# A change to a kernel

A Trainium2 kernel in Tile. Each change is traced through the code before it is run; then its result is given, and at the end why.

## The inputs

From the reference program:

~~~python
kernel_name = 'mk_seq_preln_d2_jaxref_r8_4ccac1'
~~~

The reference program's inputs, by name, type and shape:

~~~text
L0_attn_x: float32 [4, 1024, 128]
L0_attn_cpe1_w: float32 [128, 1, 3]
L0_attn_cpe1_b: float32 [128]
L0_attn_norm1_g: float32 [128]
L0_attn_norm1_b: float32 [128]
L0_attn_in_w: float32 [128, 128]
L0_attn_in_b: float32 [128]
L0_attn_actp_w: float32 [128, 128]
L0_attn_actp_b: float32 [128]
L0_attn_dwc_w: float32 [128, 1, 3]
L0_attn_dwc_b: float32 [128]
L0_attn_qk_w: float32 [128, 256]
L0_attn_qk_b: float32 [256]
L0_attn_lepe_w: float32 [128, 1, 3]
L0_attn_lepe_b: float32 [128]
L0_attn_out_w: float32 [128, 128]
L0_attn_out_b: float32 [128]
L0_attn_cpe2_w: float32 [128, 1, 3]
L0_attn_cpe2_b: float32 [128]
L0_attn_norm2_g: float32 [128]
L0_attn_norm2_b: float32 [128]
L0_attn_fc1_w: float32 [128, 512]
L0_attn_fc1_b: float32 [512]
L0_attn_fc2_w: float32 [512, 128]
L0_attn_fc2_b: float32 [128]
L0_ffn_centroids: float32 [64, 128]
L0_ffn_expert_biases: float32 [64]
L0_ffn_Ws_up: float32 [128, 64]
L0_ffn_Ws_down: float32 [64, 128]
L0_ffn_W_up: float32 [64, 128, 64]
L0_ffn_W_down: float32 [64, 64, 128]
L1_attn_Wq: float32 [128, 128]
L1_attn_Wk: float32 [128, 128]
L1_attn_Wv: float32 [128, 128]
L1_attn_Wo: float32 [128, 128]
L1_attn_bo: float32 [128]
L1_ffn_centroids: float32 [8, 128]
L1_ffn_ln_g: float32 [128]
L1_ffn_ln_b: float32 [128]
L1_ffn_w1: float32 [8, 128, 512]
L1_ffn_b1: float32 [8, 512]
L1_ffn_w2: float32 [8, 512, 128]
L1_ffn_b2: float32 [8, 128]
~~~

## The kernel

This version passes the check below. Parts that the changes do not touch are left out, as marked.

~~~python
from contextlib import ExitStack
import numpy as np
import ml_dtypes
import concourse.bacc as _bacc
import concourse.bass as bass
import concourse.tile as _tile
from concourse import mybir
from concourse.bass_utils import run_bass_kernel_spmd as _run
F32 = mybir.dt.float32
BF = mybir.dt.bfloat16
U32 = mybir.dt.uint32
AF = mybir.ActivationFunctionType
ALU = mybir.AluOpType
AX = mybir.AxisListType
PSUM = bass.MemoryType.PSUM
B, N, C, H, HD = 4, 1024, 128, 16, 8
T = B * N
NT = N // 128
EPS = 1e-5
NEG = -1e30
ECOLS = 8192
POLY = (-0.037, 0.481, -2.3, 4.917, -1.791)
VEC = ["cpe1_0", "cpe1_1", "cpe1_2", "cpe1_b", "dwc_0", "dwc_1", "dwc_2", "dwc_b",
# ... lines 24 to 26 left out
VI = {k: i for i, k in enumerate(VEC)}
WM = {}
# ... lines 29 to 33 left out
WMN = _o
ROWS = ["k_b", "fc2_b", "bo"] + [f"b2_{e}" for e in range(8)]
class Alloc:
    def __init__(self, pool):
        self.pool = pool
        self.n = 0
    def __call__(self, shape, dt=F32, tag=None, bufs=None):
        self.n += 1
        kw = {} if bufs is None else {"bufs": bufs}
        return self.pool.tile(list(shape), dt, tag=tag or f"u{self.n}", name=f"{tag or 'u'}_{self.n}", **kw)
class K:
    def __init__(self, tc, a, ctx):
        self.tc, self.a, self.nc = tc, a, tc.nc
        self.sb = Alloc(ctx.enter_context(tc.tile_pool(name="sb", bufs=1)))
        self.ps = Alloc(ctx.enter_context(tc.tile_pool(name="ps", bufs=1, space=PSUM)))
        self.dr = Alloc(ctx.enter_context(tc.tile_pool(name="dr", bufs=1, space=bass.MemoryType.DRAM)))
    def consts(self):
        nc, sb, a = self.nc, self.sb, self.a
        self.xv = a["x"].rearrange("(t p) c -> p t c", p=128)
        self.X = {}
# ... lines 54 to 57 left out
        self.rows = sb([128, 3 * C], F32, tag="rows")
        D = nc.sync.dma_start
        D(out=self.ident, in_=a["ident"])
        D(out=self.vec, in_=a["vec"])
        nq = WM["Wq"][0]
        D(out=self.wm[:, :nq], in_=a["wm"][:, :nq])
        D(out=self.rows, in_=a["rows"][0:3].rearrange("r c -> (r c)").partition_broadcast(128))
        self.rope = sb([128, 2, 128], F32, tag="rope")
        D(out=self.rope, in_=a["rope"])
        self.hm = sb([128, 128 + 16], F32, tag="hm")
        D(out=self.hm, in_=a["hm"])
        D(out=self.wm[:, nq:], in_=a["wm"][:, nq:])
        self.identb = sb([128, 128], BF, tag="identb")
        D(out=self.identb, in_=a["identb"])
        self.masks = sb([128, 2, 128], BF, tag="masks")
        D(out=self.masks, in_=a["masks"])
        self.eb = sb([128, 64], F32, tag="eb")
        D(out=self.eb, in_=a["eb"].partition_broadcast(128))
        self.wsd = sb([64, 128], F32, tag="wsd")
        D(out=self.wsd, in_=a["wsd"])
# ... lines 78 to 92 left out
    def att_consts(self):
        nc = self.nc
        one = self.E[0:3, :N // 2].bitcast(BF)
        nc.gpsimd.memset(one, 1.0)
        for t in self.va:
            nc.gpsimd.memset(t[:, :, :, 8:9], 1.0)
        for t in self.qst + self.q2st:
            nc.gpsimd.memset(t, 0.0)
        for r in range(2):
            nc.gpsimd.memset(self.kst[r * 64 + 32:r * 64 + 64], 0.0)
            nc.sync.dma_start(out=self.kst[r * 64 + 48:r * 64 + 51], in_=one.unsqueeze(1).broadcast_to([3, 8, N]))
    def load_x(self, b):
        self.X[b] = self.sb([128, NT, C], F32, tag="X", bufs=3)
        self.nc.sync.dma_start(out=self.X[b], in_=self.xv[:, b * NT:(b + 1) * NT])
    def v(self, name):
        return self.vec[:, VI[name]:VI[name] + 1]
    def w(self, name, lo=0, n=None):
        o, m = WM[name]
        return self.wm[:, o + lo:o + lo + (n or m)]
    def row(self, name):
        i = ROWS.index(name)
        return self.rows[:, i * C:(i + 1) * C]
    def ln_stats(self, src, n, tag):
        nc = self.nc
        st = self.sb([128, n, 6], F32, tag=tag + "st", bufs=2)
        mv = self.sb([128, n, 2], F32, tag=tag + "mv", bufs=2)
        for i in range(n):
            nc.vector.bn_stats(st[:, i], src[i])
            nc.vector.bn_aggr(mv[:, i], st[:, i])
        rs = self.sb([128, n], F32, tag=tag + "rs", bufs=2)
        nc.gpsimd.tensor_scalar(rs, mv[:, :, 1], EPS, None, op0=ALU.add)
        nc.gpsimd.tensor_tensor(rs, rs, self.mhalf[:, :n], op=ALU.pow)
        return mv, rs
    def norm_T(self, src, n, tag, evac):
        nc = self.nc
        mv, rs = self.ln_stats(src, n, tag)
        for i0 in range(0, n, 4):
            p = self.ps([128, 512], F32, tag="mm", bufs=2)
            for i in range(i0, i0 + 4):
                y = self.sb([128, 128], F32, tag="lny", bufs=3)
                nc.vector.tensor_scalar(y, src[i], mv[:, i, 0:1], rs[:, i:i + 1], op0=ALU.subtract, op1=ALU.mult)
                nc.tensor.transpose(p[:, (i - i0) * 128:(i - i0 + 1) * 128], y, self.ident)
            evac(p, i0)
    def conv(self, out, src, name, scale=None, bias=None, lo=0, n=N):
        nc = self.nc
        o = out[:, lo:lo + n]
        s1 = scale if scale is not None else self.v(name + "_1")
        if bias is None:
            nc.vector.tensor_scalar(o, src[:, 1 + lo:1 + lo + n], s1, None, op0=ALU.mult)
        else:
            nc.vector.tensor_scalar(o, src[:, 1 + lo:1 + lo + n], s1, bias, op0=ALU.mult, op1=ALU.add)
        nc.vector.scalar_tensor_tensor(o, src[:, lo:lo + n], self.v(name + "_0"), o, op0=ALU.mult, op1=ALU.add)
        nc.vector.scalar_tensor_tensor(o, src[:, 2 + lo:2 + lo + n], self.v(name + "_2"), o, op0=ALU.mult, op1=ALU.add)
    def padded(self, tag):
        t = self.sb([128, N + 2], F32, tag=tag)
        self.nc.gpsimd.memset(t[:, 0:1], 0.0)
        self.nc.gpsimd.memset(t[:, N + 1:N + 2], 0.0)
        return t
    SETS = {"A": "natural_log_exp_and_others", "B": "exp_and_others", "G": "gelu_and_others", "T": "gelu_apprx_tanh_and_others"}
    def after(self, later, earlier):
        self.tc.add_manual_dep(later, earlier.name, mybir.DependencyInfo(mybir.DependencyClass.NoSync, mybir.DependencyReason.DATA),
                               reason="activation table order")
    def table(self, t):
        if self.tab == t:
            return
        p = self.nc.scalar.preload_act_table_set(self.SETS[t]).ins
        for i in self.bound + (self.exps_open if t in "GT" else []):
            self.after(p, i)
        if t in "GT":
            self.exps_open = []
        if self.pre is not None:
            self.after(p, self.pre)
        self.bound = []
        if self.tab in (None, "G"):
            self.pre_e = p
        self.tab, self.pre = t, p
    def act(self, kind, *args, **kw):
        i = self.nc.scalar.activation(*args, **kw).ins
        if kind == "E":
            assert self.tab in ("A", "B")
            self.exps_open.append(i)
            self.after(i, self.pre_e)
        else:
            assert self.tab == kind, (self.tab, kind)
            self.bound.append(i)
            self.after(i, self.pre)
    def mm(self, shape=(128, 512), dt=F32):
        return self.ps(list(shape), dt, tag="mm", bufs=2)
    def silu(self, out, u, u_sc, bias, t):
        nc = self.nc
        self.act('B', t, u, AF.Tanh, bias=u_sc, scale=0.5)
        nc.vector.tensor_scalar(out, u, bias, 0.5, op0=ALU.add, op1=ALU.mult)
        nc.vector.scalar_tensor_tensor(out, t, 1.0, out, op0=ALU.add, op1=ALU.mult)
    def mlla(self, b):
        nc, sb = self.nc, self.sb
        mm = self.mm
        V = nc.vector
        halves = ((0, 512), (512, 512))
        yield "A", 1
        X = self.X[b]
# ... lines 193 to 197 left out
        x1 = sb([128, N], F32, tag="x1")
# ... lines 199 to 212 left out
        for lo, n in halves:
# ... lines 214 to 217 left out
        for lo, n in halves:
# ... lines 219 to 221 left out
            t = sb([128, 512], F32, tag="el", bufs=2)
# ... lines 223 to 227 left out
        for lo, n in halves:
            yield "B", 1
            t = sb([128, 512], F32, tag="el", bufs=2)
# ... lines 231 to 250 left out
            e = sb([128, 512], F32, tag="el", bufs=2)
# ... lines 252 to 271 left out
        for lo, n in halves:
# ... lines 273 to 275 left out
            e = sb([128, 512], F32, tag="el", bufs=2)
# ... lines 277 to 291 left out
        at = sb([128, N], F32, tag="vt")
        for h, (lo, n) in enumerate(halves):
# ... lines 294 to 307 left out
        for lo, n in halves:
# ... lines 309 to 313 left out
        x3 = sb([128, N], F32, tag="x1")
# ... lines 315 to 329 left out
        for h, (lo, n) in enumerate(halves):
# ... lines 331 to 344 left out
    def router(self, b, c):
        nc, sb = self.nc, self.sb
        V = nc.vector
        yield "A", 1
        X = self.X[b]
# ... lines 350 to 360 left out
        V.tensor_tensor(bi, ap, self.eb.unsqueeze(1).broadcast_to([128, 4, 64]), op=ALU.add)
        self.act('E', sg, ap, AF.Exp, scale=-1.0)
        V.tensor_scalar(sg, sg, 1.0, None, op0=ALU.add)
# ... lines 364 to 368 left out
        V.tensor_tensor(rp, rp, bi, op=ALU.not_equal)
        V.tensor_tensor(sg, sg, rp, op=ALU.mult)
        sm = sb([128, 4], F32, tag="r_sm")
        V.tensor_reduce(sm, sg, axis=AX.X, op=ALU.add)
        V.tensor_scalar(sm, sm, 1e-8, None, op0=ALU.add)
        V.reciprocal(sm, sm)
        V.scalar_tensor_tensor(sg, sg, 0.5, sm.unsqueeze(2).broadcast_to([128, 4, 64]), op0=ALU.mult, op1=ALU.mult)
        yield "A", 1
        tp = self.mm((64, 512))
        for i in range(4):
            nc.tensor.transpose(tp[:, i * 128:(i + 1) * 128], sg[:, i], self.ident)
        cw = sb([64, 512], F32, tag="el", bufs=2)
# ... lines 381 to 383 left out
    def experts(self, b, c):
        nc, sb, ps = self.nc, self.sb, self.ps
        cwd = self.cwd[c]
        wr = hd = None
        for p in range(33):
            yield "B", 2
            if p == 0:
                xf = self.xf[c]
                acc = ps([128, 512], F32, tag="acc")
                if b == 0:
                    E = self.E
# ... lines 395 to 401 left out
                    cwr = [sb([128, N], F32, tag=t) for t in ("x1", "act", "kt")]
# ... lines 403 to 416 left out
            t = sb([128, 512], F32, tag="el", bufs=2) if b else sb([128, 1024], F32, tag="L", bufs=2)[:, :512]
# ... lines 418 to 427 left out
        y = sb([128, 512], F32, tag="el", bufs=2)
# ... lines 429 to 434 left out
    def moe(self, b):
        self.xf = {}
        yield from self.router(b, 0)
        yield from self.router(b, 1)
        yield from self.experts(b, 0)
        yield from self.experts(b, 1)
        self.ready = b
    def side(self):
        for b in range(1, B):
            yield from self.moe(b)
            if b + 1 < B:
                self.load_x(b + 1)
                yield from self.mlla(b + 1)
    def parts(self, x, key, lo, n):
        nc, sb = self.nc, self.sb
        G = nc.gpsimd
# ... lines 451 to 458 left out
        for c, pt, m in runs:
            src = p[:, :m, :n] if pt is None else p[:, pt:pt + 1, :n].broadcast_to([128, m, n])
            nc.sync.dma_start(out=o[:, c:c + m], in_=src)
    def stack(self, dst, key, lo, n):
        v = self.scr[key].rearrange("(t r d) c n -> r (d c) t n", t=8, r=2)
        for r in range(2):
            d = dst[r * 64:r * 64 + 48]
            self.nc.sync.dma_start(out=d if key == "k" else d[:, :, r], in_=v[r, :, :, lo:lo + n])
    def att_proj(self, b):
        nc, sb = self.nc, self.sb
        X = self.X[b]
        self.qf = sb([128, N], F32, tag="qf")
        for h in range(2):
            lo = h * 512
            xa = sb([128, 512], F32, tag="xa", bufs=2)
            self.norm_T([X[:, h * 4 + i] for i in range(4)], 4, "ln", lambda p, i0: nc.scalar.copy(xa, p))
            p = self.mm()
            nc.tensor.matmul(p, lhsT=self.w("Wk"), rhs=xa, start=True, stop=True)
            kf = sb([128, 512], F32, tag="kf")
            nc.scalar.mul(kf, p, float(1.0 / np.sqrt(HD)))
            self.parts(kf, "k", lo, 512)
            p = self.mm()
            nc.tensor.matmul(p, lhsT=self.w("Wq"), rhs=xa, start=True, stop=True)
            nc.scalar.copy(self.qf[:, lo:lo + 512], p)
            self.parts(self.qf[:, lo:lo + 512], "q", lo, 512)
            p = self.mm((128, 4, H, 8))
            for i in range(4):
                nc.tensor.matmul(p[:, i].rearrange("p h d -> p (h d)"), lhsT=xa[:, i * 128:(i + 1) * 128],
                                 rhs=self.w("Wv"), start=True, stop=True)
            nc.vector.tensor_copy(self.va[b % 2][:, h * 4:h * 4 + 4, :, 0:8], p)
    def fill(self, ib, hp, off):
        nc, ps = self.nc, self.ps
        n = 128 * (ib + 1)
        qs = self.qst[ib // 2 % 2]
        qsl = slice(ib % 2 * 128, ib % 2 * 128 + 128)
        if n <= 512:
            t = ps([128, 2, 512], F32, tag="big", bufs=2)
            S = [t[:, 0, :n], t[:, 1, :n]]
        else:
            S = [ps([128, 1024], F32, tag="big", bufs=2)[:, :n] for _ in range(2)]
# ... lines 499 to 506 left out
        for r in range(2):
            h = 2 * hp + r
            nc.vector.tensor_scalar(self.E[:, off + r * n:off + (r + 1) * n], S[r], 1.0, None, op0=ALU.mult, op1=ALU.max,
                                    accum_out=st["m"][:, h:h + 1])
        nc.gpsimd.tensor_scalar(st["nm"][:, 2 * hp:2 * hp + 2], st["m"][:, 2 * hp:2 * hp + 2], -1.0, 0.0, op0=ALU.mult, op1=ALU.add)
    def exps(self, ib, hp, off):
        n = 128 * (ib + 1)
        st = self.st[ib]
        for r in range(2):
            h = 2 * hp + r
            e = self.E[:, off + r * n:off + (r + 1) * n]
            self.act('E', e, e, AF.Exp, bias=st["nm"][:, h:h + 1], accum_out=st["Z"][:, h:h + 1])
        self.nc.gpsimd.tensor_scalar(st["Zs"][:, 2 * hp:2 * hp + 2], st["Z"][:, 2 * hp:2 * hp + 2], 1e-9, 0.0, op0=ALU.mult, op1=ALU.add)
    def lns(self, ib, hp, off):
        n = 128 * (ib + 1)
        st = self.st[ib]
        for r in range(2):
            h = 2 * hp + r
            e = self.E[:, off + r * n:off + (r + 1) * n]
            L = self.sb([128, 1024], F32, tag="L", bufs=2)[:, :n]
            self.act('A', L, e, AF.Ln, bias=st["Zs"][:, h:h + 1])
            self.nc.vector.tensor_tensor_reduce(L, e, L, 1.0, 0.0, op0=ALU.mult, op1=ALU.add, accum_out=st["A"][:, h:h + 1])
    def stats(self, ib):
        self.st[ib] = {k: self.sb([128, H], F32, tag="st" + k, bufs=3) for k in ("m", "nm", "Z", "Zs", "A")}
    def entropy(self, ib):
        nc, sb = self.nc, self.sb
        st = self.st[ib]
        V, G = nc.vector, nc.gpsimd
        isl = slice(ib * 128, ib * 128 + 128)
        rz, Hh, pl, be = (sb([128, H], F32, tag=f"s{i}", bufs=2) for i in range(4))
        V.reciprocal(rz, st["Z"])
        self.act('A', Hh, st["Z"], AF.Ln)
        V.tensor_tensor(rz, st["A"], rz, op=ALU.mult)
        V.tensor_tensor(Hh, Hh, rz, op=ALU.subtract)
        V.tensor_scalar(pl, Hh, POLY[0], POLY[1], op0=ALU.mult, op1=ALU.add)
        V.tensor_tensor(pl, pl, Hh, op=ALU.mult)
        V.scalar_tensor_tensor(pl, pl, POLY[2], Hh, op0=ALU.add, op1=ALU.mult)
        V.scalar_tensor_tensor(pl, pl, POLY[3], Hh, op0=ALU.add, op1=ALU.mult)
        V.tensor_scalar(be, Hh, 0.5, None, op0=ALU.is_gt)
        V.scalar_tensor_tensor(pl, pl, POLY[4], be, op0=ALU.add, op1=ALU.mult)
        V.tensor_scalar(be, pl, 1.0, None, op0=ALU.max)
        bmb = sb([128, 2, 3, 8], BF, tag="s5", bufs=2)
        r0 = sb([128, 2, 8], F32, tag="s6", bufs=2)
        G.tensor_tensor(r0, be.rearrange("p (t r) -> p r t", r=2), st["nm"].rearrange("p (t r) -> p r t", r=2), op=ALU.mult)
        G.tensor_copy(bmb[:, :, 0], r0)
        G.tensor_tensor(r0, r0, bmb[:, :, 0], op=ALU.subtract)
        G.tensor_copy(bmb[:, :, 1], r0)
        G.tensor_tensor(bmb[:, :, 2], r0, bmb[:, :, 1], op=ALU.subtract)
        pb = self.big()
        tp = pb[:48, 512:576].bitcast(BF)
        nc.tensor.transpose(tp, bmb.rearrange("p r a t -> p (r a t)"), self.identb)
        ts = sb([48, 128], BF, tag="s7", bufs=2)
        V.tensor_copy(ts, tp)
        nc.sync.dma_start(out=self.bms.rearrange("r a t n -> (r a t) n")[:, isl], in_=ts)
        bb = sb([128, H, 8], F32, tag="s8")
        G.tensor_copy(bb, be.unsqueeze(2).broadcast_to([128, H, 8]))
        bp = pb[:, :128]
        nc.tensor.transpose(bp, bb.rearrange("p h d -> p (h d)"), self.ident)
        q2 = sb([128, 128], F32, tag="s8")
        V.tensor_tensor(q2, self.qf[:, isl], bp, op=ALU.mult)
        self.parts(q2, "Q", ib * 128, 128)
        if ib % 2 == 0:
            qt = ib // 2
            d = self.q2st[qt % 2]
            self.stack(d, "Q", qt * 256, 256)
            for r in range(2):
                nc.sync.dma_start(out=d[r * 64 + 48:r * 64 + 51, :, r], in_=self.bms[r, :, :, qt * 256:qt * 256 + 256])
    def p2(self, b, qt, g, jb):
        nc, sb, ps = self.nc, self.sb, self.ps
        nj = 2 * qt + 2
        if jb == 0:
            if g == 0:
                self.ots = sb([128, 4, 256], F32, tag="ots")
            self.ot = ps([128, 256], F32, tag="ot")
            nc.tensor.matmul(self.ot, lhsT=self.masks[0:1, 1, :], rhs=self.masks[0:1].rearrange("p a n -> p (a n)"), start=True, stop=False)
        ot = self.ot
        i0 = max(0, 128 * jb - 256 * qt)
        diag = jb >= 2 * qt
        q2 = self.q2st[qt % 2]
        S = ps([128, 2, 2, 256], F32, tag="big", bufs=2)
# ... lines 587 to 591 left out
        if diag:
            for r in range(2):
                nc.tensor.matmul(S[:, r, :, i0:i0 + 128], lhsT=self.identb,
                                 rhs=self.masks[:, 1:2].broadcast_to([128, 2, 128]), start=False, stop=True)
        pt = sb([128, 1024], F32, tag="PT", bufs=2).rearrange("p (r k n) -> p r k n", r=2, k=2)
        self.act('E', pt[:, :, :, i0:], S[:, :, :, i0:], AF.Exp)
        for k in range(2):
            for r in range(2):
                hq = 2 * k + r
                nc.tensor.matmul(ot[hq * 32:hq * 32 + 9, i0:], lhsT=self.va[b % 2][:, jb, 4 * g + hq],
                                 rhs=pt[:, r, k, i0:], start=False, stop=(jb == nj - 1))
        if jb == nj - 1:
            nc.vector.tensor_copy(self.ots[:, g], ot)
            if g == 3:
                self.p2_out(b, qt)
    def big(self):
        return self.ps([128, 1024], F32, tag="big", bufs=2)
    def p2_out(self, b, qt):
        nc, sb = self.nc, self.sb
        tm = self.big().rearrange("p (i g h d) -> p i g h d", i=2, g=4, h=4)
        for i in range(2):
            for g in range(4):
                nc.tensor.transpose(tm[:, i, g].rearrange("p h d -> p (h d)"), self.ots[:, g, i * 128:i * 128 + 128], self.ident)
        rz = sb([128, 2, 16, 1], F32, tag="rz")
        tv = tm.rearrange("p i g h d -> p i (g h) d")
        nc.vector.reciprocal(rz, tv[:, :, :, 8:9])
        on = sb([128, 2, 16, 8], F32, tag="on")
        nc.vector.tensor_tensor(on, tv[:, :, :, 0:8], rz.broadcast_to([128, 2, 16, 8]), op=ALU.mult)
        p = self.big()
        for i in range(2):
            nc.tensor.transpose(p[:, i * 128:i * 128 + 128], on[:, i].rearrange("p h d -> p (h d)"), self.ident)
        onT = sb([128, 256], F32, tag="on")
        nc.scalar.copy(onT, p[:, :256])
        p = self.big()
        for i in range(2):
            nc.tensor.matmul(p[:, i * 128:i * 128 + 128], lhsT=onT[:, i * 128:i * 128 + 128], rhs=self.w("Wo"), start=True, stop=True)
        xs = self.X[b][:, qt * 2:qt * 2 + 2]
        nc.vector.tensor_tensor(xs, xs, p[:, :256].rearrange("p (i c) -> p i c", i=2), op=ALU.add)
    def dump(self, b):
        self.nc.sync.dma_start(out=self.a["out"].rearrange("(t p) c -> p t c", p=128)[:, b * NT:(b + 1) * NT], in_=self.X[b])
    def tail_setup(self):
        self.base = self.dr([T, 2 * C], F32, tag="base")
        self.sc = self.sb([128, 8, T // 128], F32, tag="sc")
    def tail_consts(self):
        nc, sb = self.nc, self.sb
        D = nc.sync.dma_start
        self.tri = sb([128, 128], BF, tag="r1s")
        D(out=self.tri, in_=self.a["tri"])
        self.oneb = sb([128, 128], BF, tag="z")
        nc.gpsimd.memset(self.oneb, 1.0)
        self.b2r = sb([128, 8, C], F32, tag="kt")
        D(out=self.b2r, in_=self.a["rows"][3:11].partition_broadcast(128))
        self.cst = sb([128, 6, 15], F32, tag="hm")
        D(out=self.cst, in_=self.a["cst"].rearrange("a b -> (a b)").partition_broadcast(128).rearrange("p (a b) -> p a b", a=6))
        self.iob = sb([128, 128 + 4], BF, tag="rope")
        D(out=self.iob, in_=self.a["iob"].partition_broadcast(128))
        self.tp = sb([128, 32, 2], BF, tag="rows")
        D(out=self.tp, in_=self.a["tp"])
    def tail_pre(self, b):
        nc, sb = self.nc, self.sb
        X = self.X[b]
        for h in range(2):
            t0 = b * NT + h * 4
            bt = sb([128, 4, 256], F32, tag="L", bufs=2)
            mv, rs = self.ln_stats([X[:, h * 4 + i] for i in range(4)], 4, "ln")
            for i in range(4):
                nc.vector.tensor_scalar(bt[:, i, :128], X[:, h * 4 + i], mv[:, i, 0:1], rs[:, i:i + 1], op0=ALU.subtract, op1=ALU.mult)
            mv, rs = self.ln_stats([bt[:, i, :128] for i in range(4)], 4, "ln")
            p = self.big()
            for i in range(4):
                n0 = bt[:, i, 128:]
                nc.vector.tensor_scalar(n0, bt[:, i, :128], mv[:, i, 0:1], rs[:, i:i + 1], op0=ALU.subtract, op1=ALU.mult)
                nc.tensor.transpose(p[:, i * 128:(i + 1) * 128], n0, self.ident)
            nc.gpsimd.tensor_tensor(bt[:, :, :128], bt[:, :, :128], X[:, h * 4:h * 4 + 4], op=ALU.add)
            nc.sync.dma_start(out=self.base.rearrange("(t p) c -> p t c", p=128)[:, t0:t0 + 4], in_=bt)
            nT = sb([128, 512], F32, tag="xa", bufs=2)
            nc.vector.tensor_scalar(nT, p[:, :512], self.v("lng"), self.v("lnb"), op0=ALU.mult, op1=ALU.add)
            s = p[:, 512:544].rearrange("p (t e) -> p t e", t=4)
            for i in range(4):
                nc.tensor.matmul(s[:, i], lhsT=nT[:, i * 128:(i + 1) * 128], rhs=self.w("cent2"), start=True, stop=True)
            nc.vector.tensor_copy(self.sc[:, :, t0:t0 + 4], s.rearrange("p t e -> p e t"))
    def tail(self):
        nc, sb, ps = self.nc, self.sb, self.ps
        V = nc.vector
        nt = T // 128
        self.tail_consts()
        sc = self.sc
        mm2 = sb([128, 16], F32, tag="t_mm")
        V.tensor_reduce(mm2[:, :8], sc, axis=AX.X, op=ALU.max)
        V.tensor_reduce(mm2[:, 8:], sc, axis=AX.X, op=ALU.min)
        V.tensor_scalar(mm2[:, 8:], mm2[:, 8:], -1.0, None, op0=ALU.mult)
        p = ps([16, 128], F32, tag="mm", bufs=2)
        nc.tensor.transpose(p, mm2, self.ident)
        m1 = sb([16, 1], F32, tag="t_m1")
        V.tensor_reduce(m1, p, axis=AX.X, op=ALU.max)
        dg = sb([16, 16 + 128], F32, tag="t_dg")
        V.tensor_scalar(dg[:, :16], self.ident[:16, :16], m1, None, op0=ALU.mult)
        V.memset(dg[:, 16:], 1.0)
        p = ps([128, 16], F32, tag="mm", bufs=2)
        nc.tensor.matmul(p, lhsT=dg[:, 16:], rhs=dg[:, :16], start=True, stop=True)
        V.tensor_copy(mm2, p)
        rg = sb([128, 8], F32, tag="t_rg")
        V.tensor_tensor(rg, mm2[:, :8], mm2[:, 8:], op=ALU.add)
        V.tensor_scalar(rg, rg, 1e-30, None, op0=ALU.max)
        V.reciprocal(rg, rg)
        V.tensor_scalar(rg, rg, float(2 ** 24 - 128), None, op0=ALU.mult)
        V.tensor_tensor(sc, sc, mm2[:, 8:].unsqueeze(2).broadcast_to([128, 8, nt]), op=ALU.add)
        V.tensor_tensor(sc, sc, rg.unsqueeze(2).broadcast_to([128, 8, nt]), op=ALU.mult)
        ki = sb([128, 8, nt], mybir.dt.int32, tag="on")
        V.tensor_scalar(ki, sc, 32.0, None, op0=ALU.add)
        V.tensor_copy(sc, ki)
        tk = sb([128, nt], F32, tag="t_tk")
        V.memset(tk, 0.0)
        yield
        for e in range(8):
            sel = sb([128, nt], BF, tag="t_sel", bufs=2)
            if e < 7:
                ke = sb([128, nt], F32, tag="t_ke", bufs=2)
                V.scalar_tensor_tensor(ke, tk, -float(2 ** 26), sc[:, e], op0=ALU.mult, op1=ALU.add)
                b = sb([128, 1], F32, tag="t_b", bufs=2)
                V.memset(b, 0.0)
                for j in range(6):
                    step = float(16 ** (5 - j))
                    cm = sb([128, 2048], BF, tag="PT", bufs=2)[:, :15 * nt].rearrange("p (a t) -> p a t", a=15)
                    V.scalar_tensor_tensor(cm, ke.unsqueeze(1).broadcast_to([128, 15, nt]), b,
                                           self.cst[:, j].unsqueeze(2).broadcast_to([128, 15, nt]), op0=ALU.subtract, op1=ALU.is_ge)
                    cn = sb([128, 15], BF, tag="t_cn", bufs=2)
                    with nc.allow_low_precision("counts up to 32"):
                        V.tensor_reduce(cn, cm, axis=AX.X, op=ALU.add)
                    p = ps([128, 15], F32, tag="mm", bufs=2)
                    nc.tensor.matmul(p, lhsT=self.oneb, rhs=cn, start=True, stop=True)
                    m = sb([128, 16], F32, tag="t_m", bufs=2)
                    V.tensor_scalar(m[:, :15], p, 512.0, 0.0, op0=ALU.is_ge, op1=ALU.add, accum_out=m[:, 15:16])
                    b2 = sb([128, 1], F32, tag="t_b", bufs=2)
                    V.scalar_tensor_tensor(b2, m[:, 15:16], step, b, op0=ALU.mult, op1=ALU.add)
                    b = b2
                    yield
                gt = sb([128, nt], BF, tag="t_gt", bufs=2)
                eq = sb([128, nt], BF, tag="t_eq", bufs=2)
                cg = sb([128, 1], F32, tag="t_cg", bufs=2)
                V.tensor_scalar(eq, ke, b, None, op0=ALU.is_equal)
                V.tensor_scalar(gt, ke, b, 0.0, op0=ALU.is_gt, op1=ALU.add, accum_out=cg)
                ex = sb([128, nt], F32, tag="t_ex", bufs=2)
                exb = sb([128, nt], BF, tag="t_exb", bufs=2)
                V.tensor_tensor_scan(ex, eq, eq, 0.0, op0=ALU.add, op1=ALU.bypass)
                V.scalar_tensor_tensor(exb, ex, cg, eq, op0=ALU.add, op1=ALU.subtract)
                p = ps([128, nt], F32, tag="mm", bufs=2)
                nc.tensor.matmul(p, lhsT=self.tri, rhs=eq, start=True, stop=False)
                nc.tensor.matmul(p, lhsT=self.oneb, rhs=exb, start=False, stop=True)
                V.scalar_tensor_tensor(eq, p, 512.0, eq, op0=ALU.is_lt, op1=ALU.mult)
                V.tensor_tensor(sel, eq, gt, op=ALU.add)
                V.tensor_tensor(tk, tk, sel, op=ALU.add)
            else:
                V.tensor_scalar(sel, tk, -1.0, 1.0, op0=ALU.mult, op1=ALU.add)
            yield
            ex = sb([128, nt], F32, tag="t_ex", bufs=2)
            exb = sb([128, nt], BF, tag="t_exb", bufs=2)
            V.tensor_tensor_scan(ex, sel, sel, 0.0, op0=ALU.add, op1=ALU.bypass)
            V.tensor_tensor(exb, ex, sel, op=ALU.subtract)
            p = ps([128, nt], F32, tag="mm", bufs=2)
            nc.tensor.matmul(p, lhsT=self.tri, rhs=sel, start=True, stop=False)
            nc.tensor.matmul(p, lhsT=self.oneb, rhs=exb, start=False, stop=True)
            pos = sb([128, nt], F32, tag="t_pos", bufs=2)
            r = sb([128, nt], F32, tag="t_r", bufs=2)
            q = sb([128, nt], F32, tag="t_q", bufs=2)
            V.tensor_copy(pos, p)
            V.tensor_scalar(r, pos, 128.0, None, op0=ALU.is_ge)
            V.scalar_tensor_tensor(r, pos, 256.0, r, op0=ALU.is_ge, op1=ALU.add)
            V.scalar_tensor_tensor(r, pos, 384.0, r, op0=ALU.is_ge, op1=ALU.add)
            V.scalar_tensor_tensor(q, r, -128.0, pos, op0=ALU.mult, op1=ALU.add)
            rh = sb([128, nt, 4], BF, tag="t_rh", bufs=2)
            V.tensor_tensor(rh, r.unsqueeze(2).broadcast_to([128, nt, 4]), self.iob[:, 128:].unsqueeze(1).broadcast_to([128, nt, 4]), op=ALU.is_equal)
            V.tensor_tensor(rh, rh, sel.unsqueeze(2).broadcast_to([128, nt, 4]), op=ALU.mult)
            vv = sb([128, nt, 2, 4], BF, tag="t_vv", bufs=2)
            for i in range(2):
                V.tensor_tensor(vv[:, :, i], rh, self.tp[:, :, i].unsqueeze(2).broadcast_to([128, nt, 4]), op=ALU.mult)
            p = ps([128, 8], F32, tag="mm", bufs=2)
            for t in range(nt):
                oh = sb([128, 128], BF, tag="lny", bufs=3)
                V.tensor_scalar(oh, self.iob[:, :128], q[:, t:t + 1], None, op0=ALU.is_equal)
                nc.tensor.matmul(p, lhsT=oh, rhs=vv[:, t].rearrange("p a b -> p (a b)"), start=(t == 0), stop=(t == nt - 1))
            lo = sb([128, 4], F32, tag="t_lo", bufs=2)
            V.tensor_copy(lo, p[:, 4:8])
            ix = sb([128, 4], U32, tag="t_ix", bufs=2)
            V.scalar_tensor_tensor(ix, p[:, 0:4], 128.0, lo, op0=ALU.mult, op1=ALU.add)
            yield
            wt = sb([128, N + 2], F32, tag=("padA", "padB")[e % 2])
            w1, w2 = wt[:, :512], wt[:, 512:1024]
            nc.sync.dma_start(out=w1, in_=self.a["w1"][e])
            nc.sync.dma_start(out=w2, in_=self.a["w2"][e])
            g = sb([128, 4, 2 * C], F32, tag="x1")
            for i in range(4):
                nc.gpsimd.indirect_dma_start(out=g[:, i], out_offset=None, in_=self.base,
                                             in_offset=bass.IndirectOffsetOnAxis(ap=ix[:, i:i + 1], axis=0))
            p = ps([128, 512], F32, tag="mm", bufs=2)
            for i in range(4):
                nc.tensor.transpose(p[:, i * 128:(i + 1) * 128], g[:, i, C:], self.ident)
            nT = sb([128, 512], F32, tag="tm", bufs=2)
            V.tensor_scalar(nT, p, self.v("lng"), self.v("lnb"), op0=ALU.mult, op1=ALU.add)
            V.tensor_tensor(g[:, :, :C], g[:, :, :C], self.b2r[:, e].unsqueeze(1).broadcast_to([128, 4, C]), op=ALU.add)
            hd = sb([128, 4, 512], F32, tag="hd")
            for c in range(4):
                p = ps([128, 512], F32, tag="mm", bufs=2)
                nc.tensor.matmul(p, lhsT=w1[:, c * 128:(c + 1) * 128], rhs=nT, start=True, stop=True)
                self.act('T', hd[:, c], p, AF.Gelu_apprx_tanh, bias=self.v(f"b1_{e * 4 + c}"))
                yield
            p = ps([128, 4, 128], F32, tag="mm", bufs=2)
            for i in range(4):
                for c in range(4):
                    nc.tensor.matmul(p[:, i], lhsT=hd[:, c, i * 128:(i + 1) * 128], rhs=w2[:, c * 128:(c + 1) * 128],
                                     start=(c == 0), stop=(c == 3))
            o = sb([128, 4, C], F32, tag="act")
            V.tensor_tensor(o, g[:, :, :C], p, op=ALU.add)
            for i in range(4):
                nc.gpsimd.indirect_dma_start(out=self.a["out"], out_offset=bass.IndirectOffsetOnAxis(ap=ix[:, i:i + 1], axis=0),
                                             in_=o[:, i], in_offset=None)
            yield
class Side:
    def __init__(self, gen):
        self.g = gen
        self.next = next(gen, None)
        self.done = 0.0
    def step(self):
        c = self.next[1]
        self.next = next(self.g, None)
        self.done += c
        return c
    @property
    def kind(self):
        return self.next[0] if self.next else None
SIDE_TOTAL = (206.0, 206.0, 150.0, 0.0)
def build(tc, a, upto=4):
    with ExitStack() as ctx:
# ... lines 825 to 833 left out
        while pro.kind:
            table("G" if pro.kind == "G" else "B")
            pro.step()
        k.load_x(1)
        s0, s1 = Side(k.moe(0)), Side(k.mlla(1))
        while s0.kind or s1.kind:
            p = s1 if s1.kind and (not s0.kind or s1.done * 2.2 < s0.done - 6) else s0
            table("G" if p.kind == "G" else "B")
            p.step()
        k.att_consts()
        if upto == 4:
            k.tail_setup()
        side = Side(k.side())
        def side_run(budget, kinds="AB"):
            while budget > 0 and side.kind and side.kind in kinds:
                if side.kind in "BG":
                    table(side.kind)
                budget -= side.step()
            return budget
        def drain(b):
            while k.ready < b and side.kind:
                if side.kind in "BG" or k.tab == "G":
                    table("G" if side.kind == "G" else "B")
                side.step()
        p2q, fresh = [], []
        k.st = {}
        first = True
        for b in range(B):
            drain(b)
            side.done = 0.0
            k.att_proj(b)
            k.stack(k.qst[(NT // 2 - 1) % 2], "q", N - 256, 256)
            for u in p2q + fresh:
                k.p2(*u)
            p2q, fresh = [], []
            k.stack(k.kst, "k", 0, N)
            for i in range(NT):
                nc.gpsimd.tensor_tensor(k.X[b][:, i], k.X[b][:, i], k.row("bo"), op=ALU.add)
            chunks, cur, off = [], [], 0
            for ib in range(NT - 1, -1, -1):
# ... lines 874 to 882 left out
            for ci, ch in enumerate(chunks):
# ... lines 884 to 890 left out
                S = max(len(take), 12)
# ... lines 892 to 895 left out
                for s in range(S):
                    f = (s + 1) / S
                    while fi < len(ch) and fi < len(ch) * min(1.0, 1.25 * f + 0.1):
                        ib, hp, off = ch[fi]
                        if ib // 2 == loaded and ib % 2 and hp == 0 and loaded:
                            loaded -= 1
                            k.stack(k.qst[loaded % 2], "q", loaded * 256, 256)
                        if hp == 0:
                            k.stats(ib)
# ... lines 905 to 932 left out
            if upto == 3 and b:
                k.dump(b - 1)
        for u in p2q + fresh:
            k.p2(*u)
        if upto == 3:
            k.dump(B - 1)
            return
        k.tail_pre(B - 1)
        table("T")
        for _ in k.tail():
            pass
def pack(d):
    f = np.float32
    g = lambda n: np.asarray(d[n])
    m = lambda n: g("L0_attn_" + n)
    o = {}
    o["x"] = g("L0_attn_x").reshape(T, C)
    cols = {}
    for nm in ("cpe1", "dwc", "lepe", "cpe2"):
        for t in range(3):
            cols[f"{nm}_{t}"] = m(nm + "_w")[:, 0, t]
        cols[nm + "_b"] = m(nm + "_b")
    cols.update(n1g=m("norm1_g"), n1b=m("norm1_b"), n2g=m("norm2_g"), n2b=m("norm2_b"), in_b=m("in_b"), actp_b=m("actp_b"),
                q_b=m("qk_b")[:C], out_b=m("out_b"))
    cols.update(lng=g("L1_ffn_ln_g"), lnb=g("L1_ffn_ln_b"))
    for e in range(8):
        for c in range(4):
            cols[f"b1_{e * 4 + c}"] = g("L1_ffn_b1")[e, c * 128:(c + 1) * 128]
    for c in range(4):
        cols[f"fc1_b{c}"] = m("fc1_b")[c * 128:(c + 1) * 128]
    o["vec"] = np.stack([cols[k] for k in VEC], axis=1)
    ws = dict(actp=m("actp_w"), q=m("qk_w")[:, :C], k=m("qk_w")[:, C:], out=m("out_w"), fc1=m("fc1_w"),
              fc2=m("fc2_w").reshape(4, 128, C).transpose(1, 0, 2).reshape(128, 512),
              Wq=g("L1_attn_Wq").T, Wk=g("L1_attn_Wk").T, Wv=g("L1_attn_Wv").T, Wo=g("L1_attn_Wo").T,
              cent=g("L0_ffn_centroids").T, Wsu=g("L0_ffn_Ws_up"), cent2=g("L1_ffn_centroids").T)
    ws["in"] = m("in_w")
    o["wm"] = np.concatenate([ws[k] for k in WM], axis=1)
    o["rows"] = np.concatenate([np.stack([m("qk_b")[C:], m("fc2_b"), g("L1_attn_bo")]), g("L1_ffn_b2")])
    o["ident"] = np.eye(128, dtype=f)
    o["identb"] = np.eye(128, dtype=ml_dtypes.bfloat16)
    i = np.arange(128)
    mk = np.zeros((128, 2, 128), f)
    mk[:, 0] = np.where(i[None, :] > i[:, None], NEG, 0)
    mk[:, 1] = np.where(i[:, None] > i[None, :], NEG, 0)
    o["masks"] = mk.astype(ml_dtypes.bfloat16)
    sel = np.zeros((3, 32, 16, 2, 64), f)
    for p in range(16):
        for e in range(2):
            sel[:, 2 * p + e, p, e] = 1
    o["sel"] = sel.reshape(96, 2048).astype(ml_dtypes.bfloat16)
    th = f(1.0) / np.power(f(10000.0), np.arange(64, dtype=f) / f(64)).astype(f)
    R = np.zeros((128, 128), f)
    for k in range(64):
        c, s = np.cos(th[k]), np.sin(th[k])
        R[2 * k, 2 * k], R[2 * k, 2 * k + 1], R[2 * k + 1, 2 * k], R[2 * k + 1, 2 * k + 1] = c, -s, s, c
    o["rope"] = np.stack([R.T, R], axis=1)
    hh = i // HD
    o["hm"] = np.concatenate([(hh[:, None] == hh[None, :]), (hh[:, None] == np.arange(16)[None, :])], axis=1).astype(f)
    o["eb"] = g("L0_ffn_expert_biases")
    up = g("L0_ffn_W_up").reshape(32, 2, C, 64).transpose(0, 2, 1, 3).reshape(32, C, 128)
    o["wpair"] = np.concatenate([up, g("L0_ffn_W_down").reshape(32, 128, C)], axis=2).reshape(16, 2, 128, 256).transpose(0, 2, 1, 3)
    o["w1"] = g("L1_ffn_w1")
    o["w2"] = g("L1_ffn_w2").reshape(8, 4, 128, C).transpose(0, 2, 1, 3).reshape(8, 128, 512)
    bf = ml_dtypes.bfloat16
    o["tri"] = (i[:, None] < i[None, :]).astype(bf)
    o["cst"] = np.array([[c * 16 ** (5 - j) for c in range(1, 16)] for j in range(6)], f)
    o["iob"] = np.concatenate([i, np.arange(4)]).astype(bf)
    o["tp"] = np.stack([np.broadcast_to(np.arange(32), (128, 32)), np.broadcast_to(i[:, None], (128, 32))], axis=2).astype(bf)
    o["wsd"] = g("L0_ffn_Ws_down")
    return {k: np.ascontiguousarray(v) for k, v in o.items()}
def kernel(**inputs):
    ins = pack(inputs)
    nc = _bacc.Bacc("TRN2", target_bir_lowering=False, num_devices=1)
    a = {k: nc.dram_tensor(k, v.shape, mybir.dt.from_np(v.dtype), kind="ExternalInput").ap() for k, v in ins.items()}
    out = nc.dram_tensor("out_0_dram", (T, C), F32, kind="ExternalOutput")
    a["out"] = out.ap()
    with _tile.TileContext(nc, schedule_with_timeline_sim=True) as tc:
        build(tc, a)
    r = _run(nc, [ins], core_ids=[0])
    return r.results[0]["out_0_dram"].reshape(B, N, C)
~~~

## The check

Each version is built for the chip and then run in the instruction-level simulator with its race detector on. The run must end, and the outputs must be finite and agree with the reference within bounds. A version can fail by a data race, a semaphore race, a deadlock, NaN or inf, wrong values, a read of memory that it has not written, or a refusal by the build. The simulator fills memory that was never written with NaN and refuses most reads of bytes that still belong to an earlier tile. Tile gives a tile its slot at its first write; tiles of one tag take their slots in the order in which the code first writes them, while other ready work may be reordered; a deadlock over slots is found when the kernel is built.

## Change 1, to the kernel above

~~~diff
--- before.py
+++ after.py
@@ -641,12 +641,18 @@
         nc.gpsimd.memset(self.oneb, 1.0)
         self.b2r = sb([128, 8, C], F32, tag="kt")
         D(out=self.b2r, in_=self.a["rows"][3:11].partition_broadcast(128))
-        self.cst = sb([128, 6, 15], F32, tag="hm")
-        D(out=self.cst, in_=self.a["cst"].rearrange("a b -> (a b)").partition_broadcast(128).rearrange("p (a b) -> p a b", a=6))
-        self.iob = sb([128, 128 + 4], BF, tag="rope")
-        D(out=self.iob, in_=self.a["iob"].partition_broadcast(128))
-        self.tp = sb([128, 32, 2], BF, tag="rows")
-        D(out=self.tp, in_=self.a["tp"])
+        t = sb([128, 256], F32, tag="rope")
+        self.cst, self.iq, self.ir, self.idx = t[:, :96].rearrange("p (a b) -> p a b", a=6), t[:, 96:128], t[:, 128:144], t[:, 144:176]
+        D(out=t[:, :176], in_=self.a["cst"])
+        self.selc = sb([128, 384], F32, tag="rows")[:32, :224]
+        D(out=self.selc, in_=self.a["selc"])
+        self.steps = sb([128, 144], F32, tag="hm")[:, :112].rearrange("p (a b) -> p a b", a=7)
+        for j in range(6):
+            nc.gpsimd.memset(self.steps[:, j, :15], float(16 ** (5 - j)))
+        nc.gpsimd.memset(self.steps[:, 0, 15:16], 0.0)
+        self.cn = [sb([128, 16], BF, tag=f"t_cn{i}") for i in range(2)]
+        for c in self.cn:
+            nc.gpsimd.memset(c, 4.0)
     def tail_pre(self, b):
         nc, sb = self.nc, self.sb
         X = self.X[b]
@@ -672,22 +678,23 @@
             nc.vector.tensor_copy(self.sc[:, :, t0:t0 + 4], s.rearrange("p t e -> p e t"))
     def tail(self):
         nc, sb, ps = self.nc, self.sb, self.ps
-        V = nc.vector
+        V, G = nc.vector, nc.gpsimd
         nt = T // 128
         self.tail_consts()
         sc = self.sc
+        acc = lambda r, n: ps([128, 512], F32, tag="acc")[:r, :n]
         mm2 = sb([128, 16], F32, tag="t_mm")
         V.tensor_reduce(mm2[:, :8], sc, axis=AX.X, op=ALU.max)
         V.tensor_reduce(mm2[:, 8:], sc, axis=AX.X, op=ALU.min)
         V.tensor_scalar(mm2[:, 8:], mm2[:, 8:], -1.0, None, op0=ALU.mult)
-        p = ps([16, 128], F32, tag="mm", bufs=2)
+        p = acc(16, 128)
         nc.tensor.transpose(p, mm2, self.ident)
         m1 = sb([16, 1], F32, tag="t_m1")
         V.tensor_reduce(m1, p, axis=AX.X, op=ALU.max)
-        dg = sb([16, 16 + 128], F32, tag="t_dg")
+        dg = sb([128, 256], F32, tag="on")[:16, :144]
         V.tensor_scalar(dg[:, :16], self.ident[:16, :16], m1, None, op0=ALU.mult)
         V.memset(dg[:, 16:], 1.0)
-        p = ps([128, 16], F32, tag="mm", bufs=2)
+        p = acc(128, 16)
         nc.tensor.matmul(p, lhsT=dg[:, 16:], rhs=dg[:, :16], start=True, stop=True)
         V.tensor_copy(mm2, p)
         rg = sb([128, 8], F32, tag="t_rg")
@@ -702,30 +709,23 @@
         V.tensor_copy(sc, ki)
         tk = sb([128, nt], F32, tag="t_tk")
         V.memset(tk, 0.0)
-        yield
         for e in range(8):
             sel = sb([128, nt], BF, tag="t_sel", bufs=2)
             if e < 7:
                 ke = sb([128, nt], F32, tag="t_ke", bufs=2)
                 V.scalar_tensor_tensor(ke, tk, -float(2 ** 26), sc[:, e], op0=ALU.mult, op1=ALU.add)
-                b = sb([128, 1], F32, tag="t_b", bufs=2)
-                V.memset(b, 0.0)
                 for j in range(6):
-                    step = float(16 ** (5 - j))
                     cm = sb([128, 2048], BF, tag="PT", bufs=2)[:, :15 * nt].rearrange("p (a t) -> p a t", a=15)
-                    V.scalar_tensor_tensor(cm, ke.unsqueeze(1).broadcast_to([128, 15, nt]), b,
-                                           self.cst[:, j].unsqueeze(2).broadcast_to([128, 15, nt]), op0=ALU.subtract, op1=ALU.is_ge)
-                    cn = sb([128, 15], BF, tag="t_cn", bufs=2)
+                    V.scalar_tensor_tensor(cm, ke.unsqueeze(1).broadcast_to([128, 15, nt]), self.steps[:, j, 15:16],
+                                           self.cst[:, j, :15].unsqueeze(2).broadcast_to([128, 15, nt]), op0=ALU.subtract, op1=ALU.is_ge)
+                    cn = self.cn[j % 2]
                     with nc.allow_low_precision("counts up to 32"):
-                        V.tensor_reduce(cn, cm, axis=AX.X, op=ALU.add)
-                    p = ps([128, 15], F32, tag="mm", bufs=2)
+                        V.tensor_reduce(cn[:, :15], cm, axis=AX.X, op=ALU.add)
+                    p = acc(128, 16)
                     nc.tensor.matmul(p, lhsT=self.oneb, rhs=cn, start=True, stop=True)
                     m = sb([128, 16], F32, tag="t_m", bufs=2)
-                    V.tensor_scalar(m[:, :15], p, 512.0, 0.0, op0=ALU.is_ge, op1=ALU.add, accum_out=m[:, 15:16])
-                    b2 = sb([128, 1], F32, tag="t_b", bufs=2)
-                    V.scalar_tensor_tensor(b2, m[:, 15:16], step, b, op0=ALU.mult, op1=ALU.add)
-                    b = b2
-                    yield
+                    V.scalar_tensor_tensor(m, p, 512.0, self.steps[:, j], op0=ALU.is_ge, op1=ALU.mult, accum_out=self.steps[:, j + 1, 15:16])
+                b = self.steps[:, 6, 15:16]
                 gt = sb([128, nt], BF, tag="t_gt", bufs=2)
                 eq = sb([128, nt], BF, tag="t_eq", bufs=2)
                 cg = sb([128, 1], F32, tag="t_cg", bufs=2)
@@ -735,7 +735,7 @@
                 exb = sb([128, nt], BF, tag="t_exb", bufs=2)
                 V.tensor_tensor_scan(ex, eq, eq, 0.0, op0=ALU.add, op1=ALU.bypass)
                 V.scalar_tensor_tensor(exb, ex, cg, eq, op0=ALU.add, op1=ALU.subtract)
-                p = ps([128, nt], F32, tag="mm", bufs=2)
+                p = acc(128, nt)
                 nc.tensor.matmul(p, lhsT=self.tri, rhs=eq, start=True, stop=False)
                 nc.tensor.matmul(p, lhsT=self.oneb, rhs=exb, start=False, stop=True)
                 V.scalar_tensor_tensor(eq, p, 512.0, eq, op0=ALU.is_lt, op1=ALU.mult)
@@ -743,69 +743,64 @@
                 V.tensor_tensor(tk, tk, sel, op=ALU.add)
             else:
                 V.tensor_scalar(sel, tk, -1.0, 1.0, op0=ALU.mult, op1=ALU.add)
-            yield
             ex = sb([128, nt], F32, tag="t_ex", bufs=2)
             exb = sb([128, nt], BF, tag="t_exb", bufs=2)
             V.tensor_tensor_scan(ex, sel, sel, 0.0, op0=ALU.add, op1=ALU.bypass)
             V.tensor_tensor(exb, ex, sel, op=ALU.subtract)
-            p = ps([128, nt], F32, tag="mm", bufs=2)
+            p = ps([128, 256], F32, tag="ot")[:, :nt]
             nc.tensor.matmul(p, lhsT=self.tri, rhs=sel, start=True, stop=False)
             nc.tensor.matmul(p, lhsT=self.oneb, rhs=exb, start=False, stop=True)
             pos = sb([128, nt], F32, tag="t_pos", bufs=2)
             r = sb([128, nt], F32, tag="t_r", bufs=2)
             q = sb([128, nt], F32, tag="t_q", bufs=2)
-            V.tensor_copy(pos, p)
-            V.tensor_scalar(r, pos, 128.0, None, op0=ALU.is_ge)
-            V.scalar_tensor_tensor(r, pos, 256.0, r, op0=ALU.is_ge, op1=ALU.add)
-            V.scalar_tensor_tensor(r, pos, 384.0, r, op0=ALU.is_ge, op1=ALU.add)
-            V.scalar_tensor_tensor(q, r, -128.0, pos, op0=ALU.mult, op1=ALU.add)
-            rh = sb([128, nt, 4], BF, tag="t_rh", bufs=2)
-            V.tensor_tensor(rh, r.unsqueeze(2).broadcast_to([128, nt, 4]), self.iob[:, 128:].unsqueeze(1).broadcast_to([128, nt, 4]), op=ALU.is_equal)
-            V.tensor_tensor(rh, rh, sel.unsqueeze(2).broadcast_to([128, nt, 4]), op=ALU.mult)
-            vv = sb([128, nt, 2, 4], BF, tag="t_vv", bufs=2)
-            for i in range(2):
-                V.tensor_tensor(vv[:, :, i], rh, self.tp[:, :, i].unsqueeze(2).broadcast_to([128, nt, 4]), op=ALU.mult)
-            p = ps([128, 8], F32, tag="mm", bufs=2)
+            V.scalar_tensor_tensor(pos, sel, -1024.0, p, op0=ALU.mult, op1=ALU.add)
+            V.tensor_scalar(r, pos, 1.0 / 32, 31.515625, op0=ALU.mult, op1=ALU.add)
+            V.tensor_scalar(r, r, float(2 ** 23), float(2 ** 23), op0=ALU.add, op1=ALU.subtract)
+            V.scalar_tensor_tensor(q, r, -32.0, pos, op0=ALU.mult, op1=ALU.add)
+            oh = sb([128, 1024], F32, tag="L", bufs=2).rearrange("p (t q) -> p t q", t=nt)
+            rh = sb([128, 512], F32, tag="xa", bufs=2).rearrange("p (t r) -> p t r", t=nt)
+            V.tensor_tensor(rh, r.unsqueeze(2).broadcast_to([128, nt, 16]), self.ir.unsqueeze(1).broadcast_to([128, nt, 16]), op=ALU.is_equal)
+            V.tensor_tensor(oh, q.unsqueeze(2).broadcast_to([128, nt, 32]), self.iq.unsqueeze(1).broadcast_to([128, nt, 32]), op=ALU.is_equal)
+            G.tensor_tensor(rh, rh, self.idx.unsqueeze(2).broadcast_to([128, nt, 16]), op=ALU.mult)
+            p = ps([128, 256], F32, tag="ot")
             for t in range(nt):
-                oh = sb([128, 128], BF, tag="lny", bufs=3)
-                V.tensor_scalar(oh, self.iob[:, :128], q[:, t:t + 1], None, op0=ALU.is_equal)
-                nc.tensor.matmul(p, lhsT=oh, rhs=vv[:, t].rearrange("p a b -> p (a b)"), start=(t == 0), stop=(t == nt - 1))
-            lo = sb([128, 4], F32, tag="t_lo", bufs=2)
-            V.tensor_copy(lo, p[:, 4:8])
+                nc.tensor.matmul(p[:32, :16], lhsT=oh[:, t], rhs=rh[:, t], start=(t == 0), stop=(t == nt - 1))
+            ls = sb([128, 128], F32, tag="s8")[:32, :16]
+            nc.scalar.copy(ls, p[:32, :16])
+            p = ps([128, 256], F32, tag="ot")
+            for c in range(4):
+                nc.tensor.matmul(p[:, :4], lhsT=self.selc[:, 96 - 32 * c:224 - 32 * c], rhs=ls[:, 4 * c:4 * c + 4], start=(c == 0), stop=(c == 3))
             ix = sb([128, 4], U32, tag="t_ix", bufs=2)
-            V.scalar_tensor_tensor(ix, p[:, 0:4], 128.0, lo, op0=ALU.mult, op1=ALU.add)
-            yield
+            V.tensor_copy(ix, p[:, :4])
             wt = sb([128, N + 2], F32, tag=("padA", "padB")[e % 2])
             w1, w2 = wt[:, :512], wt[:, 512:1024]
             nc.sync.dma_start(out=w1, in_=self.a["w1"][e])
             nc.sync.dma_start(out=w2, in_=self.a["w2"][e])
-            g = sb([128, 4, 2 * C], F32, tag="x1")
-            for i in range(4):
-                nc.gpsimd.indirect_dma_start(out=g[:, i], out_offset=None, in_=self.base,
-                                             in_offset=bass.IndirectOffsetOnAxis(ap=ix[:, i:i + 1], axis=0))
-            p = ps([128, 512], F32, tag="mm", bufs=2)
+            g = sb([128, 4, 2 * C], F32, tag=("x1", "act")[e % 2])
+            for i in range(4):
+                G.indirect_dma_start(out=g[:, i], out_offset=None, in_=self.base,
+                                     in_offset=bass.IndirectOffsetOnAxis(ap=ix[:, i:i + 1], axis=0))
+            p = self.big()
             for i in range(4):
                 nc.tensor.transpose(p[:, i * 128:(i + 1) * 128], g[:, i, C:], self.ident)
             nT = sb([128, 512], F32, tag="tm", bufs=2)
-            V.tensor_scalar(nT, p, self.v("lng"), self.v("lnb"), op0=ALU.mult, op1=ALU.add)
-            V.tensor_tensor(g[:, :, :C], g[:, :, :C], self.b2r[:, e].unsqueeze(1).broadcast_to([128, 4, C]), op=ALU.add)
+            nc.scalar.activation(nT, p[:, :512], AF.Identity, bias=self.v("lnb"), scale=self.v("lng"))
+            G.tensor_tensor(g[:, :, :C], g[:, :, :C], self.b2r[:, e].unsqueeze(1).broadcast_to([128, 4, C]), op=ALU.add)
             hd = sb([128, 4, 512], F32, tag="hd")
             for c in range(4):
-                p = ps([128, 512], F32, tag="mm", bufs=2)
+                p = self.mm()
                 nc.tensor.matmul(p, lhsT=w1[:, c * 128:(c + 1) * 128], rhs=nT, start=True, stop=True)
                 self.act('T', hd[:, c], p, AF.Gelu_apprx_tanh, bias=self.v(f"b1_{e * 4 + c}"))
-                yield
-            p = ps([128, 4, 128], F32, tag="mm", bufs=2)
+            p = self.big()[:, :512].rearrange("p (i c) -> p i c", i=4)
             for i in range(4):
                 for c in range(4):
                     nc.tensor.matmul(p[:, i], lhsT=hd[:, c, i * 128:(i + 1) * 128], rhs=w2[:, c * 128:(c + 1) * 128],
                                      start=(c == 0), stop=(c == 3))
-            o = sb([128, 4, C], F32, tag="act")
+            o = sb([128, 4, C], F32, tag="el", bufs=2)
             V.tensor_tensor(o, g[:, :, :C], p, op=ALU.add)
             for i in range(4):
-                nc.gpsimd.indirect_dma_start(out=self.a["out"], out_offset=bass.IndirectOffsetOnAxis(ap=ix[:, i:i + 1], axis=0),
-                                             in_=o[:, i], in_offset=None)
-            yield
+                G.indirect_dma_start(out=self.a["out"], out_offset=bass.IndirectOffsetOnAxis(ap=ix[:, i:i + 1], axis=0),
+                                     in_=o[:, i], in_offset=None)
 class Side:
     def __init__(self, gen):
         self.g = gen
@@ -939,8 +934,7 @@
             return
         k.tail_pre(B - 1)
         table("T")
-        for _ in k.tail():
-            pass
+        k.tail()
 def pack(d):
     f = np.float32
     g = lambda n: np.asarray(d[n])
@@ -975,11 +969,6 @@
     mk[:, 0] = np.where(i[None, :] > i[:, None], NEG, 0)
     mk[:, 1] = np.where(i[:, None] > i[None, :], NEG, 0)
     o["masks"] = mk.astype(ml_dtypes.bfloat16)
-    sel = np.zeros((3, 32, 16, 2, 64), f)
-    for p in range(16):
-        for e in range(2):
-            sel[:, 2 * p + e, p, e] = 1
-    o["sel"] = sel.reshape(96, 2048).astype(ml_dtypes.bfloat16)
     th = f(1.0) / np.power(f(10000.0), np.arange(64, dtype=f) / f(64)).astype(f)
     R = np.zeros((128, 128), f)
     for k in range(64):
@@ -995,9 +984,10 @@
     o["w2"] = g("L1_ffn_w2").reshape(8, 4, 128, C).transpose(0, 2, 1, 3).reshape(8, 128, 512)
     bf = ml_dtypes.bfloat16
     o["tri"] = (i[:, None] < i[None, :]).astype(bf)
-    o["cst"] = np.array([[c * 16 ** (5 - j) for c in range(1, 16)] for j in range(6)], f)
-    o["iob"] = np.concatenate([i, np.arange(4)]).astype(bf)
-    o["tp"] = np.stack([np.broadcast_to(np.arange(32), (128, 32)), np.broadcast_to(i[:, None], (128, 32))], axis=2).astype(bf)
+    cst = np.array([[c * 16 ** (5 - j) for c in range(1, 17)] for j in range(6)], f).reshape(-1)
+    cst = np.broadcast_to(np.concatenate([cst, np.arange(32) - 1024.0, np.arange(16)]), (128, 144))
+    o["cst"] = np.concatenate([cst, 128 * np.arange(32)[None, :] + i[:, None]], axis=1).astype(f)
+    o["selc"] = np.eye(32, 224, 96, dtype=f)
     o["wsd"] = g("L0_ffn_Ws_down")
     return {k: np.ascontiguousarray(v) for k, v in o.items()}
 def kernel(**inputs):
~~~

### Trace

1. Hunks in order.
- `tail_consts`: tag "rope" now holds cst, iq, ir and idx; "rows" holds selc; "hm" holds steps [128,7,16]; new tiles are t_cn0 and t_cn1.
- Start of `tail`: PSUM tiles move from tag "mm" to "acc"; dg moves to tag "on".
- Threshold search: cst[:, j, :15], steps and cn are used, and the `b` chain moves into column 15 of steps.
- Slot numbering: new arithmetic for pos, r and q; fp32 one-hots in tags "L" and "xa"; PSUM tag "ot"; ls in "s8"; a selc matmul.
- Expert FFN: g alternates between "x1" and "act"; p comes from `big()`; an Identity activation replaces a vector op; the bias add moves to GpSimd; o moves to "el".
- Driver: `k.tail()` becomes a plain call.
- `pack`: sel, iob and tp are removed; cst is rebuilt and selc is added.

2. Generator removal. Does any `yield` survive, which would make `k.tail()` do nothing? The removed lines are the one after `V.memset(tk, 0.0)`, the one in the j loop, the one after the else, the one before `wt`, the one in the c loop and the final one. None remains, so the body runs.

3. Constants. The packed cst has 6*16 + 32 + 16 = 144 columns plus 32, so 176, and `D(out=t[:, :176], in_=self.a["cst"])` matches. iq is columns 96:128 (-1024..-993), ir is 128:144 (0..15), and idx is 144:176 (128t+i). All three are loaded before use. selc is `np.eye(32, 224, 96)`, with a one at [q, q+96]; the destination [:32,:224] matches. The names iob and tp have no remaining reader in the printed code.

4. Search. Column 15 of cn is 4.0, so the ones matmul gives 128*4 = 512 there, `is_ge` 512 gives 1, and m[:,15] = steps[:, j, 15] = b. The other fifteen columns give 16^(5-j) wherever the count reaches 512. A sum along the row is b + count*step, written to steps[:, j+1, 15].
- j=0: b is the memset 0.0, and the result goes to row 1.
- j=3: row 3 was written at j=2, and the result goes to row 4.
- j=5: the result goes to row 6, column 15, which becomes `b`.

For the next expert, row 0 still holds 0.0. Row 6 columns 0..14 are never written and never read. One question remains: with `op1=ALU.mult`, does accum_out of `scalar_tensor_tensor` add? The Trainium skill does not say; a sum is what the layout needs. No fault is rested on this.

5. PSUM reuse. acc tiles are [128,512] fp32, one bank, and each is read by VectorE before the next is written. The three "ot" tiles per expert chain as count → pos, list → ls, spread → ix. Each tile's reader precedes the next tile's first write in code and does not depend on that write, so no slot cycle appears. Each matmul output stays within one bank, also inside `big()`, where only columns 0..511 are used.

6. Slot position. tri and oneb give p = s, the number of selected tokens ahead, so s = 0..511 for selected tokens. Then `pos` = s - 1024 for selected tokens, and 0..512 for the others.

7. Rounding to a block number. `V.tensor_scalar(r, pos, 1.0 / 32, 31.515625, ...)` gives (s-1024)/32 + 31.515625 = s/32 - 0.484375. With s = 32k+u this is k + u/32 - 0.484375, between k-0.484375 and k+0.484375, so the nearest integer is k. All of this is exact in fp32. Does `V.tensor_scalar(r, r, float(2 ** 23), float(2 ** 23), op0=ALU.add, op1=ALU.subtract)` deliver that integer? The Trainium skill states that VectorE computes in fp32. From 2^23 up to 2^24 the fp32 spacing is 1; just below it, in [2^22, 2^23), the spacing is 0.5.
- s=300: 9.375 - 0.484375 = 8.890625; the sum lies above 2^23 and rounds to 9. Correct, since 300 = 9*32+12.
- s=511: 15.484375 rounds to 15. Correct.
- s=0: -0.484375 + 8388608 = 8388607.515625, below 2^23. The neighbours are 8388607.5 and 8388608.0, and the nearest is 8388607.5. Subtracting gives r = -0.5, not 0.
- s=7: -0.265625 also goes to -0.5.
- s=8: -0.234375 goes to 0.

So slots 0..7 of every expert get r = -0.5.

8. Does a later line repair this? `V.tensor_tensor(rh, r..., self.ir..., op=ALU.is_equal)` compares -0.5 with 0..15, and nothing matches. The rh row for those eight tokens is all zero, so whatever oh holds (q = s-1024+16), their idx contributes nothing. In p[:32, :16], column 0, rows 0..7 receive no term and equal 0.

Unselected tokens have r of at least 32, so they add nothing either. No one else fills those slots.

9. Spread. For c=0, `selc[:, 96:224]` maps q to m=q, so ix[m, j] = ls[m, j] for m<32; for c=3 it maps q to m = q+96, columns 12..15. The map covers all 512 slots once and is sound. ix[0..7, 0] is therefore 0. The gathers stay in bounds, fetching token 0 eight times.

10. Consequence for the output. Each expert's scatter writes row 0 in place of its first eight tokens. With eight experts, 64 selected tokens are not listed, and at least 63 of them are not row 0. The only other writer of `out` is `dump`, used when `upto == 3`, while the call uses the default 4. Those rows are never written. By the stated check, never-written memory is filled with NaN, so those output rows are not finite. If the output buffer started at zero instead, the same rows would simply be wrong.

11. Remaining places. In the Identity activation, scale and bias are [128,1] SBUF operands and the input is PSUM, which ScalarE may read. GpSimd's two `tensor_tensor` calls in `tail` touch only SBUF: rh, idx, g and b2r. The vector instructions with PSUM have a single PSUM input. The g tile is [128,1024], the size of the existing "x1" and "act" tiles. The duplicate row 0 indices land one writer's data within a DMA, as the Trainium skill describes for repeated scatter indices, adding a wrong row 0 at most.

12. Weighing. The magic constant 2^23 fails for the negative fractions of slots 0..7 on every schedule, for every expert. It is independent of ordering and does not hang or break bounds. Unwritten output rows should come out as NaN; plain wrong values are the next likeliest reading. The unstated accumulation rule of step 4 ranks below this.

Verdict before the run: it produces NaN or inf (chance of passing: 5 in 100).

### Result

The version produced NaN or inf.

~~~text
output 0 (4, 1024, 128): relative error nan (under 2e-2 is asked for); farthest at (0, 1, 0): nan for 38.523502349853516; 8064 of 524288 elements are not finite
~~~

## Trying a fix

Step 7 found this fault, and step 10 its effect. The message's 8064 elements are 63 rows of 128: the 64 unlisted tokens less row 0. The repair can round with spacing 1 on both sides of the constant, as 1.5 * 2 ** 23 does.

~~~diff
--- before.py
+++ after.py
@@ -756,5 +756,5 @@
             V.scalar_tensor_tensor(pos, sel, -1024.0, p, op0=ALU.mult, op1=ALU.add)
             V.tensor_scalar(r, pos, 1.0 / 32, 31.515625, op0=ALU.mult, op1=ALU.add)
-            V.tensor_scalar(r, r, float(2 ** 23), float(2 ** 23), op0=ALU.add, op1=ALU.subtract)
+            V.tensor_scalar(r, r, float(3 * 2 ** 22), float(3 * 2 ** 22), op0=ALU.add, op1=ALU.subtract)
             V.scalar_tensor_tensor(q, r, -32.0, pos, op0=ALU.mult, op1=ALU.add)
             oh = sb([128, 1024], F32, tag="L", bufs=2).rearrange("p (t q) -> p t q", t=nt)
~~~

With 12582912 every sum stays between 2^23 and 2^24, where fp32 spacing is 1, so slots 0 to 7 round to 0 and no tie arises. Unselected tokens still give at least 32 and match nothing. All 512 slots per expert are then listed once. No tile or order changes. The remaining risk is a wrong finite value that the NaN hid, which the exact count of 63 rows makes unlikely. Chance of passing: 94 in 100.

The patched version passed the check.

The run confirms that the new constant gives finite outputs within bounds in the simulator; the patched version was not run on a chip. The patch cures the fault by changing one constant in one line. It adds no order and gives up no overlap and no part of the change. No other printed line rounds by adding and subtracting a constant, so no second place needs mending.

## Why change 1 failed

The deciding rule is fp32 spacing, 0.5 just below 2^23 and 1 from there up to 2^24, with VectorE's FP32 internal compute from the Trainium skill. Before the change r was not rounded: it was a count of `is_ge` comparisons with 128, 256 and 384, exact for every slot. By that arithmetic a chip would also leave those rows of `out` unwritten, with whatever the buffer held before (not run).

The trace in hindsight. The cause was the one forecast. Steps 7 and 8 decided it and step 10 carried it to the output; all three hold. The bound of at least 63 rows is met exactly because slots follow token order, so token 0 holds slot 0 of its expert.

Step 4 left open whether accum_out of `scalar_tensor_tensor` adds. The patched version keeps that line and passes, so the simulator does sum. Step 10's alternative of an output buffer that started at zero is excluded by the NaN. The wrong row 0 of step 11 had the same root and goes with it. No deciding step rested on left-out lines.

To carry over. When a change rounds to an integer by adding and subtracting a magic constant in fp32, evaluate it at the smallest and the largest argument: with 2^23 a negative argument falls where spacing is 0.5, so check that the sum stays in [2^23, 2^24) for both signs.
